# A change to a kernel

A Trainium2 kernel in raw Bass. Each change is traced through the code before it is run; then its result is given, and at the end why.

## The inputs

From the reference program:

~~~python
kernel_name = 'mk_audio_tower_d1_tok_aud1d1024_r4_9935ac'
~~~

The reference program's inputs, by name, type and shape:

~~~text
x: float32 [64, 4000]
L0_tok_W: float32 [256, 256]
L0_tok_b: float32 [256]
L0_attn_W_qkv: float32 [256, 768]
L0_attn_b_qkv: float32 [768]
L0_attn_W_out: float32 [256, 256]
L0_attn_b_out: float32 [256]
L0_ffn_w_gate: float32 [256, 8]
L0_ffn_w_expert: float32 [256, 256]
L0_ffn_b_expert: float32 [256]
~~~

## The kernel

This version passes the check below.

~~~python
from contextlib import ExitStack
import concourse.bass as bass
from concourse import mybir
F32 = mybir.dt.float32
BF16 = mybir.dt.bfloat16
ALU = mybir.AluOpType
ACT = mybir.ActivationFunctionType
AX = mybir.AxisListType
BATCH, SAMPLES = 64, 4000
FRAME, HOP, HID = 256, 64, 256
HEADS, HD = 16, 16
EXPERTS, CAPACITY = 8, 100
TOK = (SAMPLES - FRAME) // HOP + 1
BLOCKS = TOK + 2
PAIRS = BATCH // 2
HALF = 64
P = 128
KC = HID // P
HG = HEADS // KC
HP = HEADS // 2
EPS = 1e-5
class Pair:
    def __init__(self, i, c):
        self.static = isinstance(i, int)
        self.i, self.c = i, c
        self.n = UNROLL * i + c
        self.par = c % 2
        self.half = UNROLL // 2 * i + c // 2
    def exists(self):
        return not self.static or 0 <= self.n < PAIRS
    def __add__(self, k):
        return Pair(self.i, self.c + k)
    def __sub__(self, k):
        return Pair(self.i, self.c - k)
UNROLL = 2
LOOP_FROM, LOOP_TO = 6, PAIRS - 6
FIRST_STEP, LAST_STEP = -6, PAIRS + 1
def steps(eng, step):
    for t in range(FIRST_STEP, LOOP_FROM):
        step(Pair(0, t))
    with eng.Fori(0, (LOOP_TO - LOOP_FROM) // UNROLL) as i:
        for k in range(UNROLL):
            step(Pair(i, LOOP_FROM + k))
    for t in range(LOOP_TO, LAST_STEP + 1):
        step(Pair(0, t))
def after(eng, sem, pair, each=1):
    if pair.exists():
        eng.wait_ge(sem, (pair.n + 1) * each)
def after_latest(eng, *events):
    for sem, pair, each in events:
        if pair.exists():
            after(eng, sem, pair, each)
            return
def after_dma(eng, sems, pair, count):
    if pair.exists():
        eng.wait_ge(sems[pair.par], (pair.half + 1) * 16 * count)
def audio_tower(nc, x, tok_w, tok_b, w_qkv, b_qkv, w_out, b_out, w_gate, w_expert, b_expert,
                window, ident_in, order_in, out):
    with ExitStack() as ctx:
        def sb(name, shape, dt=F32):
            return ctx.enter_context(nc.sbuf_tensor(name, shape, dt))
        def ps(name, shape, dt=F32):
            return ctx.enter_context(nc.psum_tensor(name, shape, dt))
        def sem(name):
            return ctx.enter_context(nc.semaphore(name))
        ident = sb("ident", [P, P])
        order_f = sb("order_f", [P, 2 * P + EXPERTS])
        order = sb("order", [P, 2 * P], BF16)
        rank = order_f[:, 2 * P:2 * P + EXPERTS]
        win = sb("win", [P, KC])
        wtok = sb("wtok", [P, KC, HID])
        wqkv = sb("wqkv", [P, KC, 3 * HID])
        wout = sb("wout", [P, KC, HID])
        wffn = sb("wffn", [P, KC, HID + EXPERTS])
        tokb = sb("tokb", [P, HID])
        expb = sb("expb", [P, HID])
        outb = sb("outb", [P, HID])
        qkvb = sb("qkvb", [P, 3 * KC])
        qkb, vb = qkvb[:, 0:2 * KC], qkvb[:, 2 * KC:3 * KC]
        vb_wide = sb("vb_wide", [P, KC, P])
        sums_of = sb("sums_of", [P, 2 * HD])
        eps = sb("eps", [P, 1])
        half_exp = sb("half_exp", [P, 1])
        blk = [sb(f"blk{j}", [P, P]) for j in range(2)]
        blkT = [sb(f"blkT{j}", [P, P + 4]) for j in range(2)]
        h = [sb(f"h{j}", [P, HID]) for j in range(2)]
        xn = [sb(f"xn{j}", [P, HID]) for j in range(2)]
        xnT = [sb(f"xnT{j}", [P, KC, P]) for j in range(2)]
        qk = [sb(f"qk{j}", [P, 2 * KC, P]) for j in range(2)]
        kdiag = [sb(f"kdiag{j}", [P, KC * 2, HG, TOK]) for j in range(2)]
        vdiag = [sb(f"vdiag{j}", [P, 2, HP, 2 * HD]) for j in range(2)]
        top = [sb(f"top{j}", [P, HEADS]) for j in range(2)]
        shifted = [sb(f"shifted{j}", [P, HEADS, TOK]) for j in range(2)]
        prob = [sb(f"prob{j}", [P, HEADS, HALF]) for j in range(2)]
        probT = [sb(f"probT{j}", [P, HP, P]) for j in range(2)]
        rsum = [sb(f"rsum{j}", [P, KC, P]) for j in range(2)]
        attT = [sb(f"attT{j}", [P, KC, P]) for j in range(2)]
        h2 = [sb(f"h2_{j}", [P, HID]) for j in range(2)]
        xn2 = [sb(f"xn2_{j}", [P, HID]) for j in range(2)]
        xn2T = [sb(f"xn2T{j}", [P, KC, P]) for j in range(2)]
        y_raw = [sb(f"y_raw{j}", [P, HID + EXPERTS]) for j in range(2)]
        y = [sb(f"y{j}", [P, HID]) for j in range(2)]
        res = [sb(f"res{j}", [P, HID]) for j in range(2)]
        stat = [[sb(f"stat{l}_{j}", [P, 6]) for j in range(2)] for l in range(2)]
        mv = [[sb(f"mv{l}_{j}", [P, 2]) for j in range(2)] for l in range(2)]
        veps = [[sb(f"veps{l}_{j}", [P, 1]) for j in range(2)] for l in range(2)]
        rstd = [[sb(f"rstd{l}_{j}", [P, 1]) for j in range(2)] for l in range(2)]
        resid = sb("resid", [P, PAIRS * HID])
        gtop = [sb(f"gtop{j}", [P, 1]) for j in range(2)]
        glog = [sb(f"glog{j}", [P, EXPERTS]) for j in range(2)]
        gexp = [sb(f"gexp{j}", [P, EXPERTS]) for j in range(2)]
        gsum = [sb(f"gsum{j}", [P, 1]) for j in range(2)]
        gate = [sb(f"gate{j}", [P, 1]) for j in range(2)]
        ghit = [sb(f"ghit{j}", [P, EXPERTS]) for j in range(2)]
        gbest = [sb(f"gbest{j}", [P, 1]) for j in range(2)]
        mask = [sb(f"mask{j}", [P, EXPERTS], BF16) for j in range(2)]
        place = [sb(f"place{j}", [P, EXPERTS]) for j in range(2)]
        keep8 = [sb(f"keep8_{j}", [P, EXPERTS]) for j in range(2)]
        kept = [sb(f"kept{j}", [P, 1]) for j in range(2)]
        weight = [sb(f"weight{j}", [P, 1]) for j in range(2)]
        carry = sb("carry", [P, EXPERTS])
        ps_s = ps("ps_s", [P, KC, 512])
        ps_pT = ps("ps_pT", [P, HP, P])
        ps_qk = ps("ps_qk", [P, 2 * KC, P])
        ps_t = ps("ps_t", [P, 512])
        ps_p = ps("ps_p", [P, 512])
        ps_o = ps("ps_o", [P, 2, KC, P])
        s_w_tok = sem("s_w_tok")
        s_w_qkv = sem("s_w_qkv")
        s_w_out = sem("s_w_out")
        s_w_ffn = sem("s_w_ffn")
        s_blocks = [sem(f"s_blocks{j}") for j in range(2)]
        s_kdiag = [sem(f"s_kdiag{j}") for j in range(2)]
        s_stored = [sem(f"s_stored{j}") for j in range(2)]
        s_zeroed = sem("s_zeroed")
        s_wtok = sem("s_wtok")
        s_order = sem("s_order")
        s_vb_wide = sem("s_vb_wide")
        s_vb_mm = sem("s_vb_mm")
        s_outb = sem("s_outb")
        blkT_done = sem("blkT_done")
        tok_done = sem("tok_done")
        xnT_done = sem("xnT_done")
        qk_done = sem("qk_done")
        v_done = sem("v_done")
        score_done = sem("score_done")
        pT_done = sem("pT_done")
        pv_done = sem("pv_done")
        out_done = sem("out_done")
        xn2T_done = sem("xn2T_done")
        ffn_done = sem("ffn_done")
        count_done = sem("count_done")
        blkT_ready = sem("blkT_ready")
        xnT_ready = sem("xnT_ready")
        v_ready = sem("v_ready")
        prob_ready = sem("prob_ready")
        pT_ready = sem("pT_ready")
        xn2T_ready = sem("xn2T_ready")
        gsum_ready = sem("gsum_ready")
        qk_ready = sem("qk_ready")
        y_raw_ready = sem("y_raw_ready")
        h_ready = sem("h_ready")
        stat_ready = [sem(f"stat_ready{l}") for l in range(2)]
        mv_ready = [sem(f"mv_ready{l}") for l in range(2)]
        xn_ready = sem("xn_ready")
        top_ready = sem("top_ready")
        shifted_ready = sem("shifted_ready")
        rsum_ready = sem("rsum_ready")
        att_ready = sem("att_ready")
        h2_ready = sem("h2_ready")
        xn2_ready = sem("xn2_ready")
        gtop_ready = sem("gtop_ready")
        glog_ready = sem("glog_ready")
        ghit_ready = sem("ghit_ready")
        gbest_ready = sem("gbest_ready")
        mask_ready = sem("mask_ready")
        gate_ready = sem("gate_ready")
        place_ready = sem("place_ready")
        kept_ready = sem("kept_ready")
        weight_ready = sem("weight_ready")
        carry_ready = sem("carry_ready")
        res_ready = sem("res_ready")
        veps_ready = [sem(f"veps_ready{l}") for l in range(2)]
        rstd_ready = [sem(f"rstd_ready{l}") for l in range(2)]
        resid_ready = sem("resid_ready")
        y_ready = sem("y_ready")
        block = ctx.enter_context(nc.Block())
        def row(v):
            return bass.AP(tensor=v.tensor, offset=v.offset, ap=[[0, P], [1, v.shape[0]]])
        @block.sync
        def _(sp):
            loads = [
                (s_w_tok, wtok[:], tok_w.rearrange("(c p) n -> p c n", p=P)),
                (s_w_tok, ident[:], ident_in),
                (s_w_tok, win[:], window),
                (s_w_tok, tokb[:], row(tok_b)),
                (s_w_qkv, wqkv[:], w_qkv.rearrange("(c p) n -> p c n", p=P)),
                (s_w_qkv, qkvb[:], b_qkv),
                (s_w_out, wout[:], w_out.rearrange("(c p) n -> p c n", p=P)),
                (s_w_out, outb[:], row(b_out)),
                (s_w_ffn, wffn[:, :, 0:HID], w_expert.rearrange("(c p) n -> p c n", p=P)),
                (s_w_ffn, wffn[:, :, HID:], w_gate.rearrange("(c p) n -> p c n", p=P)),
                (s_w_ffn, expb[:], row(b_expert)),
                (s_w_ffn, order_f[:], order_in),
            ]
            def load_blocks(u):
                after(sp, blkT_done, u - 2)
                for b in range(2):
                    src = x[0:1, 0:P]
                    src = bass.AP(tensor=src.tensor, offset=(2 * u.n + b) * SAMPLES, ap=[[HOP, BLOCKS], [1, P]])
                    sp.dma_start(blk[u.par][HALF * b:HALF * b + BLOCKS, :], src).then_inc(s_blocks[u.par], 16)
            def spread_k(u):
                after(sp, qk_ready, u, 2 * KC)
                for hh in range(HG):
                    rows = slice(HD * hh, HD * hh + HD)
                    src = qk[u.par][rows, KC:2 * KC, :].rearrange("p c (b n) -> p (c b) n", b=2)[:, :, 0:TOK]
                    sp.dma_start(kdiag[u.par][rows, :, hh, :], src).then_inc(s_kdiag[u.par], 16)
            def store(u):
                after(sp, res_ready, u)
                for b in range(2):
                    dst = bass.AP(tensor=out.tensor, offset=(2 * u.n + b) * TOK * HID, ap=[[HID, TOK], [1, HID]])
                    sp.dma_start(dst, res[u.par][HALF * b:HALF * b + TOK, :]).then_inc(s_stored[u.par], 16)
            sp.wait_ge(s_zeroed, 1)
            first = True
            def step(t):
                nonlocal first
                if (t - 2).exists():
                    store(t - 2)
                if (t + 2).exists():
                    if t.static and t.n == -2:
                        sp.wait_ge(s_zeroed, 2)
                    spread_k(t + 2)
                if (t + 6).exists():
                    load_blocks(t + 6)
                if first:
                    for landed, dst, src in loads:
                        sp.dma_start(dst, src).then_inc(landed, 16)
                    first = False
            steps(sp, step)
            for j in range(2):
                sp.wait_ge(s_stored[j], PAIRS // 2 * 2 * 16)
        @block.gpsimd
        def _(pool):
            for t_ in blk:
                last = nc.gpsimd.memset(t_[:], 0.0)
            last.then_inc(s_zeroed, 1)
            for t_ in kdiag:
                last = nc.gpsimd.memset(t_[:], 0.0)
            last.then_inc(s_zeroed, 1)
            nc.gpsimd.memset(eps[:], EPS)
            nc.gpsimd.memset(half_exp[:], -0.5)
            for t_ in blkT + vdiag + prob + attT + [carry, sums_of]:
                last = nc.gpsimd.memset(t_[:], 0.0)
            last.then_inc(s_zeroed, 1)
            pool.wait_ge(s_zeroed, 3)
            def inverse_deviation(l, u):
                after(pool, mv_ready[l], u)
                nc.gpsimd.tensor_tensor(veps[l][u.par][:], mv[l][u.par][:, 1:2], eps[:], ALU.add).then_inc(veps_ready[l], 1)
                after(pool, veps_ready[l], u)
                nc.gpsimd.tensor_tensor(rstd[l][u.par][:], veps[l][u.par][:], half_exp[:], ALU.pow).then_inc(rstd_ready[l], 1)
            def attention_residual(u):
                if u.static and u.n == 0:
                    pool.wait_ge(s_outb, 1)
                after(pool, h_ready, u)
                nc.gpsimd.tensor_tensor(resid[:, bass.ds(u.n * HID, HID)], h[u.par][:], outb[:], ALU.add).then_inc(resid_ready, 1)
            def expert_bias(u):
                after(pool, y_raw_ready, u)
                after(pool, res_ready, u - 2)
                nc.gpsimd.tensor_tensor(y[u.par][:], y_raw[u.par][:, 0:HID], expb[:], ALU.add).then_inc(y_ready, 1)
            def step(t):
                if (t - 2).exists():
                    expert_bias(t - 2)
                if (t - 1).exists():
                    inverse_deviation(1, t - 1)
                if (t + 3).exists():
                    inverse_deviation(0, t + 3)
                    attention_residual(t + 3)
            steps(pool, step)
        @block.scalar
        def _(act):
            act.wait_ge(s_zeroed, 3)
            def transposed_xn2(u):
                after(act, xn2T_done, u)
                after(act, ffn_done, u - 2)
                nc.scalar.copy(xn2T[u.par][:], ps_t[:, 0:HID]).then_inc(xn2T_ready, 1)
            def exponentials(u):
                after(act, pT_done, u - 2, KC)
                for g in range(KC):
                    act.wait_ge(shifted_ready, u.n * KC + g + 1)
                    part = slice(g * HG, (g + 1) * HG)
                    nc.scalar.activation(prob[u.par][:, part, 0:TOK], shifted[u.par][:, part, :], ACT.Exp).then_inc(prob_ready, 1)
            def values(u):
                after(act, v_done, u)
                after(act, pv_done, u - 2)
                for r in range(2):
                    rows = slice(HALF * r, HALF * r + HALF)
                    nc.scalar.copy(vdiag[u.par][rows, :, :, HD * r:HD * r + HD],
                                   ps_t[rows, 0:HID].rearrange("k (b p d) -> k b p d", b=2, d=HD)).then_inc(v_ready, 1)
            def queries_keys(u):
                after(act, qk_done, u)
                after(act, score_done, u - 2)
                after_dma(act, s_kdiag, u - 2, HG)
                for m in range(2 * KC):
                    nc.scalar.activation(qk[u.par][:, m, :], ps_qk[:, m, :], ACT.Identity, bias=qkb[:, m:m + 1]).then_inc(qk_ready, 1)
            def expert(u):
                after(act, ffn_done, u)
                after(act, y_ready, u - 2)
                after(act, glog_ready, u - 2)
                nc.scalar.copy(y_raw[u.par][:], ps_p[:, 0:HID + EXPERTS]).then_inc(y_raw_ready, 1)
            def gate_sum(u):
                after(act, glog_ready, u)
                nc.scalar.activation(gexp[u.par][:], glog[u.par][:], ACT.Exp, accum_out=gsum[u.par][:]).then_inc(gsum_ready, 1)
            def transposed_blocks(u):
                after(act, blkT_done, u)
                after(act, tok_done, u - 2)
                nc.scalar.copy(blkT[u.par][:, 0:P], ps_t[:, 0:P]).then_inc(blkT_ready, 1)
            def transposed_probs(u):
                after(act, pv_done, u - 2)
                for g in range(KC):
                    if u.exists():
                        act.wait_ge(pT_done, u.n * KC + g + 1)
                    part = slice(g * HP // KC, (g + 1) * HP // KC)
                    nc.scalar.copy(probT[u.par][:, part, :], ps_pT[:, part, :]).then_inc(pT_ready, 1)
            def transposed_xn(u):
                after(act, xnT_done, u)
                after(act, v_done, u - 2)
                nc.scalar.copy(xnT[u.par][:], ps_t[:, 0:HID]).then_inc(xnT_ready, 1)
            def step(t):
                if (t + 2).exists():
                    transposed_xn(t + 2)
                if (t - 2).exists():
                    expert(t - 2)
                if t.exists():
                    exponentials(t)
                if (t + 1).exists():
                    values(t + 1)
                if (t - 2).exists():
                    gate_sum(t - 2)
                if t.exists():
                    transposed_probs(t)
                if (t + 2).exists():
                    queries_keys(t + 2)
                if (t + 4).exists():
                    transposed_blocks(t + 4)
                if (t - 1).exists():
                    transposed_xn2(t - 1)
            steps(act, step)
        @block.vector
        def _(dve):
            def window_weights():
                dve.wait_ge(s_w_tok, 4 * 16)
                for c in range(KC):
                    nc.vector.tensor_scalar(wtok[:, c, :], wtok[:, c, :], win[:, c:c + 1], None, ALU.mult).then_inc(s_wtok, 1)
            def value_bias():
                dve.wait_ge(s_w_qkv, 2 * 16)
                dve.wait_ge(s_zeroed, 3)
                for c in range(KC):
                    nc.vector.tensor_scalar(vb_wide[:, c, :], vb[:, c:c + 1].to_broadcast([P, P]), 1.0 / HID ** 0.5, None, ALU.mult).then_inc(s_vb_wide, 1)
                for r in range(2):
                    last = nc.vector.memset(sums_of[HALF * r:HALF * r + TOK, HD * r:HD * r + HD], HID ** 0.5)
                last.then_inc(s_vb_wide, 1)
            def output_bias():
                dve.wait_ge(s_w_out, 2 * 16)
                dve.wait_ge(s_vb_mm, 1)
                nc.vector.tensor_tensor(outb[:], ps_p[:, 0:HID], outb[:], ALU.add).then_inc(s_outb, 1)
            def token_order():
                dve.wait_ge(s_w_ffn, 4 * 16)
                nc.vector.tensor_copy(order[:], order_f[:, 0:2 * P]).then_inc(s_order, 1)
            def aggregate(l, u):
                nc.vector.bn_aggr(mv[l][u.par][:], stat[l][u.par][:]).then_inc(mv_ready[l], 1)
            def residual(u):
                after(dve, res_ready, u - 2)
                after(dve, out_done, u)
                after(dve, resid_ready, u)
                nc.vector.tensor_tensor(h2[u.par][:], ps_p[:, 0:HID], resid[:, bass.ds(u.n * HID, HID)], ALU.add).then_inc(h2_ready, 1)
                after(dve, h2_ready, u)
                nc.vector.bn_stats(stat[1][u.par][:], h2[u.par][:]).then_inc(stat_ready[1], 1)
            def normalize2(u):
                after(dve, rstd_ready[1], u)
                after(dve, xn2T_done, u - 2)
                nc.vector.tensor_scalar(xn2[u.par][:], h2[u.par][:], mv[1][u.par][:, 0:1], rstd[1][u.par][:], ALU.subtract, ALU.mult).then_inc(xn2_ready, 1)
            def gate_value(u):
                after(dve, gsum_ready, u)
                nc.vector.reciprocal(gate[u.par][:], gsum[u.par][:]).then_inc(gate_ready, 1)
            def queue_places(u):
                j = u.par
                after(dve, count_done, u)
                after(dve, carry_ready, u - 1)
                nc.vector.tensor_tensor(place[j][:], ps_qk[:, 0, 0:EXPERTS], carry[:], ALU.add).then_inc(place_ready, 1)
                nc.vector.tensor_tensor(carry[:], ps_qk[:, 0, EXPERTS:2 * EXPERTS], carry[:], ALU.add).then_inc(carry_ready, 1)
            def gate_weight(u):
                j = u.par
                after(dve, place_ready, u)
                nc.vector.scalar_tensor_tensor(keep8[j][:], place[j][:], float(CAPACITY), mask[j][:], ALU.is_le, ALU.mult,
                                               accum_out=kept[j][:]).then_inc(kept_ready, 1)
                after(dve, kept_ready, u)
                after(dve, gate_ready, u)
                nc.vector.tensor_tensor(weight[j][:], kept[j][:], gate[j][:], ALU.mult).then_inc(weight_ready, 1)
            def result(u):
                after(dve, weight_ready, u)
                after(dve, y_ready, u)
                after_dma(dve, s_stored, u - 2, 2)
                nc.vector.scalar_tensor_tensor(res[u.par][:], y[u.par][:], weight[u.par][:], h2[u.par][:], ALU.mult, ALU.add).then_inc(res_ready, 1)
            def maximum(u):
                after(dve, score_done, u)
                nc.vector.tensor_reduce(top[u.par][:].rearrange("q (g h) -> q g h", g=KC),
                                        ps_s[:, :, 0:HG * TOK].rearrange("q g (h k) -> q g h k", h=HG), AX.X, ALU.max).then_inc(top_ready, 1)
                after(dve, top_ready, u)
                after(dve, prob_ready, u - 2, KC)
            def shift(u, g):
                part = slice(g * HG, (g + 1) * HG)
                nc.vector.tensor_tensor(shifted[u.par][:, part, :], ps_s[:, g, 0:HG * TOK].rearrange("q (h k) -> q h k", h=HG),
                                        top[u.par][:, part].unsqueeze(2).to_broadcast([P, HG, TOK]), ALU.subtract).then_inc(shifted_ready, 1)
            def logits(u):
                j = u.par
                after(dve, y_raw_ready, u)
                nc.vector.tensor_reduce(gtop[j][:], y_raw[j][:, HID:], AX.X, ALU.max).then_inc(gtop_ready, 1)
                after(dve, gtop_ready, u)
                nc.vector.tensor_scalar(glog[j][:], y_raw[j][:, HID:], gtop[j][:], None, ALU.subtract).then_inc(glog_ready, 1)
            def best_expert(u):
                j = u.par
                after(dve, glog_ready, u)
                nc.vector.scalar_tensor_tensor(ghit[j][:], glog[j][:], 0.0, rank, ALU.is_ge, ALU.mult).then_inc(ghit_ready, 1)
                after(dve, ghit_ready, u)
                nc.vector.tensor_reduce(gbest[j][:], ghit[j][:], AX.X, ALU.max).then_inc(gbest_ready, 1)
                after(dve, gbest_ready, u)
                nc.vector.tensor_scalar(mask[j][:], rank, gbest[j][:], None, ALU.is_equal).then_inc(mask_ready, 1)
            def tokens(u):
                after(dve, tok_done, u)
                after(dve, resid_ready, u - 2)
                nc.vector.tensor_tensor(h[u.par][:], ps_p[:, 0:HID], tokb[:], ALU.add).then_inc(h_ready, 1)
                after(dve, h_ready, u)
                nc.vector.bn_stats(stat[0][u.par][:], h[u.par][:]).then_inc(stat_ready[0], 1)
            def normalize(u):
                after(dve, rstd_ready[0], u)
                after(dve, xnT_done, u - 2)
                nc.vector.tensor_scalar(xn[u.par][:], h[u.par][:], mv[0][u.par][:, 0:1], rstd[0][u.par][:], ALU.subtract, ALU.mult).then_inc(xn_ready, 1)
            def real_tokens(a):
                return a.rearrange("f c (b n) -> f c b n", b=2)[:, :, :, 0:TOK]
            def inverse_sums(u):
                after(dve, pv_done, u)
                nc.vector.reciprocal(real_tokens(rsum[u.par][:]), real_tokens(ps_o[:, 1, :, :])).then_inc(rsum_ready, 1)
            def attention_out(u):
                after(dve, rsum_ready, u)
                after(dve, out_done, u - 2)
                nc.vector.tensor_tensor(real_tokens(attT[u.par][:]), real_tokens(ps_o[:, 0, :, :]), real_tokens(rsum[u.par][:]), ALU.mult).then_inc(att_ready, 1)
            def step(t):
                if t.static and t.n == -2:
                    value_bias()
                if t.static and t.n == -1:
                    output_bias()
                    token_order()
                if (t + 2).exists():
                    normalize(t + 2)
                if (t - 1).exists():
                    inverse_sums(t - 1)
                    attention_out(t - 1)
                if t.exists():
                    maximum(t)
                    shift(t, 0)
                    shift(t, 1)
                if (t - 2).exists():
                    logits(t - 2)
                if (t - 1).exists():
                    residual(t - 1)
                    after(dve, stat_ready[1], t - 1)
                if (t - 2).exists():
                    best_expert(t - 2)
                if (t - 1).exists():
                    aggregate(1, t - 1)
                if (t + 3).exists():
                    tokens(t + 3)
                if (t - 1).exists():
                    normalize2(t - 1)
                if (t + 3).exists():
                    after(dve, stat_ready[0], t + 3)
                if (t - 2).exists():
                    gate_value(t - 2)
                if (t + 3).exists():
                    aggregate(0, t + 3)
                if (t - 2).exists():
                    queue_places(t - 2)
                    gate_weight(t - 2)
                    result(t - 2)
            window_weights()
            steps(dve, step)
        @block.tensor
        def _(pe):
            pe.wait_ge(s_w_tok, 4 * 16)
            pe.wait_ge(s_wtok, KC)
            def output_bias():
                pe.wait_ge(s_w_out, 2 * 16)
                pe.wait_ge(s_vb_wide, KC + 1)
                pe.wait_ge(h_ready, 2)
                for c in range(KC):
                    last = nc.tensor.matmul(ps_p[:, 0:HID], vb_wide[:, c, :], wout[:, c, :], start=(c == 0), stop=(c == KC - 1))
                last.then_inc(s_vb_mm, 1)
                pe.wait_ge(s_outb, 1)
                pe.wait_ge(s_order, 1)
            def transpose_blocks(u):
                after_dma(pe, s_blocks, u, 2)
                after_latest(pe, (v_ready, u - 3, 2), (xnT_ready, u - 2, 1), (blkT_ready, u - 1, 1))
                nc.tensor.transpose(ps_t[:, 0:P], blk[u.par][:], ident[:]).then_inc(blkT_done, 1)
            def tokens(u):
                after(pe, blkT_ready, u)
                after_latest(pe, (h2_ready, u - 4, 1), (h_ready, u - 1, 1))
                for c in range(KC):
                    last = nc.tensor.matmul(ps_p[:, 0:HID], blkT[u.par][:, 2 * c:2 * c + P], wtok[:, c, :], start=(c == 0), stop=(c == KC - 1))
                last.then_inc(tok_done, 1)
            def transpose_xn(u):
                after(pe, xn_ready, u)
                after_latest(pe, (xn2T_ready, u - 4, 1), (blkT_ready, u + 1, 1))
                for c in range(KC):
                    last = nc.tensor.transpose(ps_t[:, P * c:P * c + P], xn[u.par][:, P * c:P * c + P], ident[:])
                last.then_inc(xnT_done, 1)
            def queries_keys(u):
                after(pe, xnT_ready, u)
                after_latest(pe, (carry_ready, u - 5, 1), (qk_ready, u - 1, 2 * KC))
                for m in range(2 * KC):
                    for c in range(KC):
                        last = nc.tensor.matmul(ps_qk[:, m, :], wqkv[:, c, P * m:P * m + P], xnT[u.par][:, c, :], start=(c == 0), stop=(c == KC - 1))
                last.then_inc(qk_done, 1)
            def values(u):
                after_latest(pe, (xnT_ready, u + 1, 1), (xn2T_ready, u - 3, 1))
                for b in range(2):
                    for c in range(KC):
                        for r in range(2):
                            w = wqkv[:, c, 2 * HID:3 * HID].rearrange("f (p r d) -> f r p d", r=2, d=HD)[:, r]
                            last = nc.tensor.matmul(ps_t[HALF * r:HALF * r + HALF, P * b:P * b + P],
                                                    xnT[u.par][:, c, HALF * b:HALF * b + HALF], w,
                                                    start=(c == 0), stop=(c == KC - 1))
                last.then_inc(v_done, 1)
            def scores(u):
                after_dma(pe, s_kdiag, u, HG)
                after(pe, qk_ready, u, 2 * KC)
                after(pe, shifted_ready, u - 1, KC)
                for g in range(KC):
                    for b in range(2):
                        last = nc.tensor.matmul(ps_s[HALF * b:HALF * b + HALF, g, 0:HG * TOK],
                                                qk[u.par][:, g, HALF * b:HALF * b + HALF],
                                                kdiag[u.par][:, 2 * g + b, :, :].rearrange("p h k -> p (h k)"), start=True, stop=True)
                last.then_inc(score_done, 1)
            def transpose_probs(u):
                after(pe, pT_ready, u - 1, KC)
                for p in range(HP):
                    if p % (HP // KC) == 0:
                        pe.wait_ge(prob_ready, u.n * KC + p // (HP // KC) + 1)
                    last = nc.tensor.transpose(ps_pT[:, p, :], prob[u.par][:, 2 * p:2 * p + 2, :].rearrange("q h k -> q (h k)"), ident[:])
                    if p % (HP // KC) == HP // KC - 1:
                        last.then_inc(pT_done, 1)
            def weighted_values(u):
                after(pe, v_ready, u, 2)
                after(pe, att_ready, u - 1)
                quads = HP // KC
                for g in range(KC):
                    pe.wait_ge(pT_ready, u.n * KC + g + 1)
                    for b in range(2):
                        for c in range(quads):
                            p = g * quads + c
                            nc.tensor.matmul(ps_o[2 * HD * c:2 * HD * (c + 1), 0, g, HALF * b:HALF * b + HALF],
                                             vdiag[u.par][:, b, p, :], probT[u.par][:, p, HALF * b:HALF * b + HALF], start=True, stop=True)
                for c in range(quads):
                    last = nc.tensor.matmul(ps_o[2 * HD * c:2 * HD * (c + 1), 1, :, :], sums_of[:], probT[u.par][:, c::quads, :], start=True, stop=True)
                last.then_inc(pv_done, 1)
            def project(u):
                after(pe, att_ready, u)
                after_latest(pe, (y_raw_ready, u - 1, 1), (h_ready, u + 3, 1))
                for c in range(KC):
                    last = nc.tensor.matmul(ps_p[:, 0:HID], attT[u.par][:, c, :], wout[:, c, :], start=(c == 0), stop=(c == KC - 1))
                last.then_inc(out_done, 1)
            def transpose_xn2(u):
                after(pe, xn2_ready, u)
                after_latest(pe, (blkT_ready, u + 5, 1), (v_ready, u + 2, 2), (xn2T_ready, u - 1, 1))
                for c in range(KC):
                    last = nc.tensor.transpose(ps_t[:, P * c:P * c + P], xn2[u.par][:, P * c:P * c + P], ident[:])
                last.then_inc(xn2T_done, 1)
            def expert(u):
                after(pe, xn2T_ready, u)
                after_latest(pe, (h_ready, u + 4, 1), (h2_ready, u, 1))
                for c in range(KC):
                    last = nc.tensor.matmul(ps_p[:, 0:HID + EXPERTS], xn2T[u.par][:, c, :], wffn[:, c, :], start=(c == 0), stop=(c == KC - 1))
                last.then_inc(ffn_done, 1)
            def counts(u):
                after(pe, mask_ready, u)
                after_latest(pe, (qk_ready, u + 4, 2 * KC), (carry_ready, u - 1, 1))
                for c in range(2):
                    last = nc.tensor.matmul(ps_qk[:, 0, EXPERTS * c:EXPERTS * (c + 1)], order[:, P * c:P * c + P], mask[u.par][:], start=True, stop=True)
                last.then_inc(count_done, 1)
            def step(t):
                if t.static and t.n == -2:
                    pe.wait_ge(s_w_qkv, 2 * 16)
                if t.static and t.n == -1:
                    output_bias()
                if t.exists():
                    scores(t)
                if (t + 2).exists():
                    transpose_xn(t + 2)
                if (t - 2).exists():
                    expert(t - 2)
                if (t + 2).exists():
                    queries_keys(t + 2)
                if (t - 1).exists():
                    project(t - 1)
                if (t + 1).exists():
                    values(t + 1)
                if t.exists():
                    transpose_probs(t)
                if (t + 3).exists():
                    tokens(t + 3)
                if (t + 4).exists():
                    transpose_blocks(t + 4)
                if t.exists():
                    weighted_values(t)
                if (t - 2).exists():
                    counts(t - 2)
                if (t - 1).exists():
                    transpose_xn2(t - 1)
            steps(pe, step)
_INS = ["x", "L0_tok_W", "L0_tok_b", "L0_attn_W_qkv", "L0_attn_b_qkv", "L0_attn_W_out", "L0_attn_b_out",
        "L0_ffn_w_gate", "L0_ffn_w_expert", "L0_ffn_b_expert"]
def kernel(**inputs):
    import numpy as np
    import concourse.bacc as bacc
    from concourse.bass_utils import run_bass_kernel_spmd
    window = np.hanning(FRAME).astype(np.float32).reshape(KC, P).T
    ident = np.eye(P, dtype=np.float32)
    real = (np.arange(P) % HALF < TOK)[:, None]
    upto = np.arange(P)[:, None] <= np.arange(P)[None, :]
    rank = np.broadcast_to(EXPERTS - np.arange(EXPERTS), (P, EXPERTS))
    order = np.concatenate([upto & real, np.broadcast_to(real, (P, P)), rank], 1).astype(np.float32)
    inputs = dict(inputs, L0_attn_b_qkv=np.asarray(inputs["L0_attn_b_qkv"]).reshape(3 * KC, P).T)
    nc = bacc.Bacc("TRN2", target_bir_lowering=False, num_devices=1)
    arrays, args = {}, []
    consts = {"window": window, "ident": ident, "order": order}
    for name in _INS + list(consts):
        a = np.ascontiguousarray(consts[name] if name in consts else inputs[name])
        arrays[f"in_{name}"] = a
        args.append(nc.dram_tensor(f"in_{name}", a.shape, mybir.dt.from_np(a.dtype), kind="ExternalInput").ap())
    out = nc.dram_tensor("out", (BATCH, TOK, HID), F32, kind="ExternalOutput").ap()
    audio_tower(nc, *args, out)
    r = run_bass_kernel_spmd(nc, [arrays], core_ids=[0])
    return r.results[0]["out"]
~~~

## The check

Each version is built for the chip and then run in the instruction-level simulator with its race detector on. The run must end, and the outputs must be finite and agree with the reference within bounds. A version can fail by a data race, a semaphore race, a deadlock, NaN or inf, wrong values, a read of memory that it has not written, or a refusal by the build. The simulator fills memory that was never written with NaN and refuses most reads of bytes that still belong to an earlier tile. The race detector takes semaphore waits and drains, with what follows from them, as order. Queue order serves between TensorE's matmuls and transposes, except in the row-tile case below; on another engine it does not order a compute instruction's write after an earlier compute instruction's read, whatever the distance. It also counts as data races, when nothing orders them, two engines on one PSUM bank and 32-partition quadrant, reads included; two matmuls from different row tiles of one tiling mode into one bank and quadrant; and two Pool instructions in which different Q7 cores both read or both write the same 16 partitions, the cores being counted from each operand's start partition. A wait on an engine's compute instruction covers its earlier compute instructions. Most reads of SBUF or PSUM bytes last written under another tensor's name are refused, padding included.

## Change 1, to the kernel above

~~~diff
--- before.py
+++ after.py
@@ -18,6 +18,7 @@
 KC = HID // P
 HG = HEADS // KC
 HP = HEADS // 2
+VW = 2 * HD + 2
 EPS = 1e-5
 class Pair:
     def __init__(self, i, c):
@@ -78,7 +79,6 @@
         qkvb = sb("qkvb", [P, 3 * KC])
         qkb, vb = qkvb[:, 0:2 * KC], qkvb[:, 2 * KC:3 * KC]
         vb_wide = sb("vb_wide", [P, KC, P])
-        sums_of = sb("sums_of", [P, 2 * HD])
         eps = sb("eps", [P, 1])
         half_exp = sb("half_exp", [P, 1])
         blk = [sb(f"blk{j}", [P, P]) for j in range(2)]
@@ -88,12 +88,13 @@
         xnT = [sb(f"xnT{j}", [P, KC, P]) for j in range(2)]
         qk = [sb(f"qk{j}", [P, 2 * KC, P]) for j in range(2)]
         kdiag = [sb(f"kdiag{j}", [P, KC * 2, HG, TOK]) for j in range(2)]
-        vdiag = [sb(f"vdiag{j}", [P, 2, HP, 2 * HD]) for j in range(2)]
+        vdiag = [sb(f"vdiag{j}", [P, 2, HP, VW]) for j in range(2)]
         top = [sb(f"top{j}", [P, HEADS]) for j in range(2)]
         shifted = [sb(f"shifted{j}", [P, HEADS, TOK]) for j in range(2)]
         prob = [sb(f"prob{j}", [P, HEADS, HALF]) for j in range(2)]
         probT = [sb(f"probT{j}", [P, HP, P]) for j in range(2)]
-        rsum = [sb(f"rsum{j}", [P, KC, P]) for j in range(2)]
+        rsum = [sb(f"rsum{j}", [P, HP, 2]) for j in range(2)]
+        att = [sb(f"att{j}", [P, HID]) for j in range(2)]
         attT = [sb(f"attT{j}", [P, KC, P]) for j in range(2)]
         h2 = [sb(f"h2_{j}", [P, HID]) for j in range(2)]
         xn2 = [sb(f"xn2_{j}", [P, HID]) for j in range(2)]
@@ -122,9 +123,10 @@
         ps_s = ps("ps_s", [P, KC, 512])
         ps_pT = ps("ps_pT", [P, HP, P])
         ps_qk = ps("ps_qk", [P, 2 * KC, P])
-        ps_t = ps("ps_t", [P, 512])
+        ps_t = ps("ps_t", [P, 2, HID])
+        ps_xv, ps_ab = ps_t[:, 0, :], ps_t[:, 1, :]
         ps_p = ps("ps_p", [P, 512])
-        ps_o = ps("ps_o", [P, 2, KC, P])
+        ps_o = ps("ps_o", [P, HP, VW])
         s_w_tok = sem("s_w_tok")
         s_w_qkv = sem("s_w_qkv")
         s_w_out = sem("s_w_out")
@@ -146,6 +148,7 @@
         score_done = sem("score_done")
         pT_done = sem("pT_done")
         pv_done = sem("pv_done")
+        attT_done = sem("attT_done")
         out_done = sem("out_done")
         xn2T_done = sem("xn2T_done")
         ffn_done = sem("ffn_done")
@@ -155,6 +158,7 @@
         v_ready = sem("v_ready")
         prob_ready = sem("prob_ready")
         pT_ready = sem("pT_ready")
+        attT_ready = sem("attT_ready")
         xn2T_ready = sem("xn2T_ready")
         gsum_ready = sem("gsum_ready")
         qk_ready = sem("qk_ready")
@@ -249,7 +253,7 @@
             last.then_inc(s_zeroed, 1)
             nc.gpsimd.memset(eps[:], EPS)
             nc.gpsimd.memset(half_exp[:], -0.5)
-            for t_ in blkT + vdiag + prob + attT + [carry, sums_of]:
+            for t_ in blkT + vdiag + prob + [carry]:
                 last = nc.gpsimd.memset(t_[:], 0.0)
             last.then_inc(s_zeroed, 1)
             pool.wait_ge(s_zeroed, 3)
@@ -282,7 +286,7 @@
             def transposed_xn2(u):
                 after(act, xn2T_done, u)
                 after(act, ffn_done, u - 2)
-                nc.scalar.copy(xn2T[u.par][:], ps_t[:, 0:HID]).then_inc(xn2T_ready, 1)
+                nc.scalar.copy(xn2T[u.par][:], ps_xv).then_inc(xn2T_ready, 1)
             def exponentials(u):
                 after(act, pT_done, u - 2, KC)
                 for g in range(KC):
@@ -295,7 +299,11 @@
                 for r in range(2):
                     rows = slice(HALF * r, HALF * r + HALF)
                     nc.scalar.copy(vdiag[u.par][rows, :, :, HD * r:HD * r + HD],
-                                   ps_t[rows, 0:HID].rearrange("k (b p d) -> k b p d", b=2, d=HD)).then_inc(v_ready, 1)
+                                   ps_xv[rows, :].rearrange("k (b p d) -> k b p d", b=2, d=HD)).then_inc(v_ready, 1)
+            def transposed_att(u):
+                after(act, attT_done, u)
+                after(act, out_done, u - 2)
+                nc.scalar.copy(attT[u.par][:], ps_ab).then_inc(attT_ready, 1)
             def queries_keys(u):
                 after(act, qk_done, u)
                 after(act, score_done, u - 2)
@@ -313,7 +321,7 @@
             def transposed_blocks(u):
                 after(act, blkT_done, u)
                 after(act, tok_done, u - 2)
-                nc.scalar.copy(blkT[u.par][:, 0:P], ps_t[:, 0:P]).then_inc(blkT_ready, 1)
+                nc.scalar.copy(blkT[u.par][:, 0:P], ps_ab[:, 0:P]).then_inc(blkT_ready, 1)
             def transposed_probs(u):
                 after(act, pv_done, u - 2)
                 for g in range(KC):
@@ -324,12 +332,14 @@
             def transposed_xn(u):
                 after(act, xnT_done, u)
                 after(act, v_done, u - 2)
-                nc.scalar.copy(xnT[u.par][:], ps_t[:, 0:HID]).then_inc(xnT_ready, 1)
+                nc.scalar.copy(xnT[u.par][:], ps_xv).then_inc(xnT_ready, 1)
             def step(t):
                 if (t + 2).exists():
                     transposed_xn(t + 2)
                 if (t - 2).exists():
                     expert(t - 2)
+                if (t - 1).exists():
+                    transposed_att(t - 1)
                 if t.exists():
                     exponentials(t)
                 if (t + 1).exists():
@@ -356,8 +366,9 @@
                 dve.wait_ge(s_zeroed, 3)
                 for c in range(KC):
                     nc.vector.tensor_scalar(vb_wide[:, c, :], vb[:, c:c + 1].to_broadcast([P, P]), 1.0 / HID ** 0.5, None, ALU.mult).then_inc(s_vb_wide, 1)
-                for r in range(2):
-                    last = nc.vector.memset(sums_of[HALF * r:HALF * r + TOK, HD * r:HD * r + HD], HID ** 0.5)
+                for j in range(2):
+                    for r in range(2):
+                        last = nc.vector.memset(vdiag[j][HALF * r:HALF * r + TOK, :, :, 2 * HD + r], HID ** 0.5)
                 last.then_inc(s_vb_wide, 1)
             def output_bias():
                 dve.wait_ge(s_w_out, 2 * 16)
@@ -435,15 +446,15 @@
                 after(dve, rstd_ready[0], u)
                 after(dve, xnT_done, u - 2)
                 nc.vector.tensor_scalar(xn[u.par][:], h[u.par][:], mv[0][u.par][:, 0:1], rstd[0][u.par][:], ALU.subtract, ALU.mult).then_inc(xn_ready, 1)
-            def real_tokens(a):
-                return a.rearrange("f c (b n) -> f c b n", b=2)[:, :, :, 0:TOK]
             def inverse_sums(u):
                 after(dve, pv_done, u)
-                nc.vector.reciprocal(real_tokens(rsum[u.par][:]), real_tokens(ps_o[:, 1, :, :])).then_inc(rsum_ready, 1)
+                nc.vector.reciprocal(rsum[u.par][:], ps_o[:, :, 2 * HD:]).then_inc(rsum_ready, 1)
             def attention_out(u):
                 after(dve, rsum_ready, u)
-                after(dve, out_done, u - 2)
-                nc.vector.tensor_tensor(real_tokens(attT[u.par][:]), real_tokens(ps_o[:, 0, :, :]), real_tokens(rsum[u.par][:]), ALU.mult).then_inc(att_ready, 1)
+                after(dve, attT_done, u - 2)
+                nc.vector.tensor_tensor(att[u.par][:].rearrange("q (p r d) -> q p r d", p=HP, r=2),
+                                        ps_o[:, :, 0:2 * HD].rearrange("q p (r d) -> q p r d", r=2),
+                                        rsum[u.par][:].unsqueeze(3).to_broadcast([P, HP, 2, HD]), ALU.mult).then_inc(att_ready, 1)
             def step(t):
                 if t.static and t.n == -2:
                     value_bias()
@@ -499,8 +510,8 @@
                 pe.wait_ge(s_order, 1)
             def transpose_blocks(u):
                 after_dma(pe, s_blocks, u, 2)
-                after_latest(pe, (v_ready, u - 3, 2), (xnT_ready, u - 2, 1), (blkT_ready, u - 1, 1))
-                nc.tensor.transpose(ps_t[:, 0:P], blk[u.par][:], ident[:]).then_inc(blkT_done, 1)
+                after_latest(pe, (attT_ready, u - 5, 1), (blkT_ready, u - 1, 1))
+                nc.tensor.transpose(ps_ab[:, 0:P], blk[u.par][:], ident[:]).then_inc(blkT_done, 1)
             def tokens(u):
                 after(pe, blkT_ready, u)
                 after_latest(pe, (h2_ready, u - 4, 1), (h_ready, u - 1, 1))
@@ -509,9 +520,9 @@
                 last.then_inc(tok_done, 1)
             def transpose_xn(u):
                 after(pe, xn_ready, u)
-                after_latest(pe, (xn2T_ready, u - 4, 1), (blkT_ready, u + 1, 1))
-                for c in range(KC):
-                    last = nc.tensor.transpose(ps_t[:, P * c:P * c + P], xn[u.par][:, P * c:P * c + P], ident[:])
+                after_latest(pe, (xn2T_ready, u - 4, 1), (v_ready, u - 2, 2), (xnT_ready, u - 1, 1))
+                for c in range(KC):
+                    last = nc.tensor.transpose(ps_xv[:, P * c:P * c + P], xn[u.par][:, P * c:P * c + P], ident[:])
                 last.then_inc(xnT_done, 1)
             def queries_keys(u):
                 after(pe, xnT_ready, u)
@@ -526,7 +537,7 @@
                     for c in range(KC):
                         for r in range(2):
                             w = wqkv[:, c, 2 * HID:3 * HID].rearrange("f (p r d) -> f r p d", r=2, d=HD)[:, r]
-                            last = nc.tensor.matmul(ps_t[HALF * r:HALF * r + HALF, P * b:P * b + P],
+                            last = nc.tensor.matmul(ps_xv[HALF * r:HALF * r + HALF, P * b:P * b + P],
                                                     xnT[u.par][:, c, HALF * b:HALF * b + HALF], w,
                                                     start=(c == 0), stop=(c == KC - 1))
                 last.then_inc(v_done, 1)
@@ -551,28 +562,30 @@
             def weighted_values(u):
                 after(pe, v_ready, u, 2)
                 after(pe, att_ready, u - 1)
-                quads = HP // KC
                 for g in range(KC):
                     pe.wait_ge(pT_ready, u.n * KC + g + 1)
-                    for b in range(2):
-                        for c in range(quads):
-                            p = g * quads + c
-                            nc.tensor.matmul(ps_o[2 * HD * c:2 * HD * (c + 1), 0, g, HALF * b:HALF * b + HALF],
-                                             vdiag[u.par][:, b, p, :], probT[u.par][:, p, HALF * b:HALF * b + HALF], start=True, stop=True)
-                for c in range(quads):
-                    last = nc.tensor.matmul(ps_o[2 * HD * c:2 * HD * (c + 1), 1, :, :], sums_of[:], probT[u.par][:, c::quads, :], start=True, stop=True)
+                    for p in range(g * HP // KC, (g + 1) * HP // KC):
+                        for b in range(2):
+                            last = nc.tensor.matmul(ps_o[HALF * b:HALF * b + HALF, p, :], probT[u.par][:, p, HALF * b:HALF * b + HALF],
+                                                    vdiag[u.par][:, b, p, :], start=True, stop=True)
                 last.then_inc(pv_done, 1)
+            def transpose_att(u):
+                after(pe, att_ready, u)
+                after_latest(pe, (blkT_ready, u + 4, 1), (attT_ready, u - 1, 1))
+                for c in range(KC):
+                    last = nc.tensor.transpose(ps_ab[:, P * c:P * c + P], att[u.par][:, P * c:P * c + P], ident[:])
+                last.then_inc(attT_done, 1)
             def project(u):
-                after(pe, att_ready, u)
+                after(pe, attT_ready, u)
                 after_latest(pe, (y_raw_ready, u - 1, 1), (h_ready, u + 3, 1))
                 for c in range(KC):
                     last = nc.tensor.matmul(ps_p[:, 0:HID], attT[u.par][:, c, :], wout[:, c, :], start=(c == 0), stop=(c == KC - 1))
                 last.then_inc(out_done, 1)
             def transpose_xn2(u):
                 after(pe, xn2_ready, u)
-                after_latest(pe, (blkT_ready, u + 5, 1), (v_ready, u + 2, 2), (xn2T_ready, u - 1, 1))
-                for c in range(KC):
-                    last = nc.tensor.transpose(ps_t[:, P * c:P * c + P], xn2[u.par][:, P * c:P * c + P], ident[:])
+                after_latest(pe, (v_ready, u + 2, 2), (xn2T_ready, u - 1, 1))
+                for c in range(KC):
+                    last = nc.tensor.transpose(ps_xv[:, P * c:P * c + P], xn2[u.par][:, P * c:P * c + P], ident[:])
                 last.then_inc(xn2T_done, 1)
             def expert(u):
                 after(pe, xn2T_ready, u)
@@ -597,6 +610,8 @@
                     transpose_xn(t + 2)
                 if (t - 2).exists():
                     expert(t - 2)
+                if (t - 1).exists():
+                    transpose_att(t - 1)
                 if (t + 2).exists():
                     queries_keys(t + 2)
                 if (t - 1).exists():
~~~

### Trace

1. Hunks in order.
   - `VW = 34` is added and `sums_of` goes.
   - `vdiag` widens to [P,2,HP,34]. `rsum` becomes [P,8,2]. `att` [P,256] is new.
   - `ps_t` becomes [P,2,256] with views `ps_xv` (first half) and `ps_ab` (second half). `ps_o` becomes [P,8,34].
   - Semaphores `attT_done` and `attT_ready` are new.
   - The Pool memset list loses `attT` and `sums_of`.
   - ACT: xn, xn2 and values copies read `ps_xv`, block copies read `ps_ab`, and `transposed_att` is new, placed after `expert`.
   - DVE: ones-like columns go into `vdiag`. `inverse_sums` and `attention_out` now work with queries on partitions and write `att`.
   - PE: waits change in `transpose_blocks`, `transpose_xn` and `transpose_xn2`. `weighted_values` is rewritten, `transpose_att` is new, and `project` waits on `attT_ready`.

2. PSUM layout. `ps_s` is 2 × 512 fp32, two banks. `ps_pT` is 8 × 128 = 1024 fp32, two banks. `ps_qk` is 512 fp32, one bank. `ps_t` is 2 × 256 = 512 fp32 = 2048 bytes, one bank. `ps_p` is one bank, and `ps_o` is 8 × 34 = 272 fp32 = 1088 bytes, inside one bank. Everything ahead of `ps_t` is a whole number of banks, so both halves of `ps_t` lie in a single bank. The Trainium skill's PSUM page says that two engines on one bank and quadrant collide even at disjoint columns, reads included. So `ps_xv` and `ps_ab` still need mutual order between PE writes and ACT reads.

3. `vdiag` columns. Does each new column have a writer before its first read? Pool zeroes the whole tile and raises `s_zeroed` to 3. DVE waits for 3, then writes `vdiag[j][HALF * r:HALF * r + TOK, :, :, 2 * HD + r]` with 16. The last memset increments `s_vb_wide` to KC+1, and PE waits for that in `output_bias` at t = -1, before `weighted_values(0)` at t = 0. ACT's copies touch columns 0 to 31 only. Padding rows of columns 32 and 33 stay zero. Closed by `pe.wait_ge(s_vb_wide, KC + 1)`.

4. Attention arithmetic. The stationary operand `probT[:, p, 64b:64b+64]` is K=128, M=64, and the moving operand is 34 wide. The output is at partitions 64b, a legal column start. Columns 0–31 hold heads 2p and 2p+1, and 32–33 hold 16 times each sum. `att` in order (p r d) places head 2p+r at 32p+16r, the feature order `wout` expects, split by 128 into two transposes. Padding query rows come from zero or finite block rows and their exponentials are positive, so the reciprocal is finite. Values appear right.

5. `att` and `attT` reuse. `attention_out(u)` waits for `attT_done` of u-2 before rewriting its slot. `transposed_att(u)` waits for `out_done` of u-2. `project(u)` waits for `attT_ready` of u. `attT` is written whole, all 256 columns, so its removed memset is not needed. The next `weighted_values` still waits for `att_ready` of u-1 before overwriting `ps_o`.

6. Does the new chain deadlock? In step t PE runs `transpose_xn(t+2)`, `expert(t-2)`, `transpose_att(t-1)`, then `queries_keys(t+2)`. ACT runs `transposed_xn(t+2)`, `expert(t-2)`, `transposed_att(t-1)` in the same order. DVE's `attention_out(t-1)` needs `pv_done(t-1)` from PE step t-1. `transpose_att(t-1)` needs `blkT_ready` of t+3, made in ACT step t-1. No cycle shows.

7. Now the `ps_t` bank. The old `transpose_xn` waited with `(blkT_ready, u + 1, 1)`, covering ACT's copy of the block transpose that PE issued in the step before. The new list is `(xn2T_ready, u - 4, 1), (v_ready, u - 2, 2), (xnT_ready, u - 1, 1)`. Does anything else order that copy before the transpose?

8. First trips. At t = -4 PE issues `transpose_blocks(0)`. At t = -3 it runs `tokens(0)`, which waits for `blkT_ready` ≥ 1, then `transpose_blocks(1)`, which writes `ps_ab`. ACT then runs `nc.scalar.copy(blkT[u.par][:, 0:P], ps_ab[:, 0:P])` for u = 1 and raises `blkT_ready` to 2. At t = -2 PE comes to `transpose_xn(0)`: `after(pe, xn_ready, u)` needs 1, and `after_latest` has pairs -4, -2 and -1, none of which exists, so nothing is waited for. PE then writes `ps_xv` on all four quadrants of the same bank.

9. Could `xn_ready` ≥ 1 carry the missing order? Its chain is `normalize(0)`, `rstd_ready[0]` on Pool, `mv_ready[0]`, `bn_stats`, `h_ready`, `tok_done` of 0, `blkT_ready` ≥ 1. None of these needs `blkT_ready` ≥ 2. The DVE preamble at t = -2, `value_bias`, waits only for loads and `s_zeroed`. PE's first wait for `blkT_ready` ≥ 2 is in `tokens(1)`, later in step -2 than `transpose_xn(0)`. The ACT read of block 1 and the PE write of xn 0 are therefore unordered in one bank and quadrant.

10. A middle trip, t = 10. `transpose_xn(12)` waits for `xn2T_ready` of pair 8, which ACT raises at the end of step 9, after `transposed_blocks(13)` in step 9. ACT's queue is strict FIFO, and a wait on its later instruction covers the earlier ones, so this read is covered in steady state. The gap in step 8 belongs to the prologue, where that pair does not exist.

11. The new neighbour in steady state. `transpose_att(9)` writes `ps_ab` in step 10, after `transpose_xn(12)` in the same PE step. It waits for `att_ready` of 9 and `blkT_ready` of 13. ACT's `transposed_xn(12)` reads `ps_xv` in step 10, after `blkT_ready` of 13 was raised. Does `expert(8)` close this? It waits for `xn2T_ready` of 8, raised in ACT step 9, and `h_ready` of 12. `attention_out(9)` depends on `pv_done(9)`, not on `xnT_ready` of 12. PE's wait for `xnT_ready` of 12 is in `queries_keys(12)`, after `transpose_att(9)`. So every middle trip also leaves ACT reading one half while PE may write the other.

12. The converse pair. `values(11)` in step 10 writes `ps_xv` after `queries_keys(12)` and `project(9)`. `project` waits for `attT_ready` of 9, so that ACT read is finished. `transpose_blocks(14)` in step 10 writes `ps_ab` with waits on `attT_ready` of 9 only, while ACT's `values(11)` copy may still read `ps_xv`: the old `v_ready` entry is gone as well, and `v_ready` of 11 is first waited for in `weighted_values(11)`. This is another unordered pair.

13. Weighing. Layout, values, first writes and waits for the new buffers hold up. The split treats halves of one 2 KiB bank as independent. The first unordered pair is `transpose_xn(0)` against ACT's copy of block 1, and it recurs as `transpose_att` against `transposed_xn` in every middle step. The forecast is a data race reported as a PSUM bank conflict.

Verdict before the run: it fails with a data race (chance of passing: 4 in 100).

### Result

The version failed with a data race.

~~~text
PsumBankConflict: PSUM bank conflict (core 0): PE WRITE(ps_t) and the earlier Activation READ(ps_t) both use PSUM bank 5, partitions 0-31, and nothing orders them: the earlier instruction is Activation instruction #2 and engine PE is only synchronized with Activation instructions through #1.
Prior Instruction I-601 : ACT TensorCopy wait:S[blkT_done]>=2 out=[dt.float32@blkT1_set:[[132, 128], [1, 128]]] in=[dt.float32@ps_t_set+256:[[512, 128], [1, 128]]]  update:S[blkT_ready]++1
Current Instruction I-2033 :  PE Matmult wait:S[xn_ready]>=1 out=[dt.float32@ps_t_set:[[512, 128], [1, 128]]] in=[dt.float32@ident_set:[[128, 128], [1, 128]], dt.float32@xn0_set:[[256, 128], [1, 128]]] start_tensor_calc=True stop_tensor_calc=True is_transpose=True tile_size=(128, 128) tile_position=(0, 0) 
~~~

## Trying a fix

Steps 8 and 9 found this: PE I-2033 is `transpose_xn(0)`, and Activation I-601 is block 1's copy with `blkT_done` 2, in bank 5. Steps 11 and 12 name two siblings; `transpose_xn2` lost its `blkT_ready` entry likewise. Each writer needs the bank's previous copy, whichever half.

~~~diff
--- before.py
+++ after.py
@@ -511,5 +511,5 @@
             def transpose_blocks(u):
                 after_dma(pe, s_blocks, u, 2)
-                after_latest(pe, (attT_ready, u - 5, 1), (blkT_ready, u - 1, 1))
+                after_latest(pe, (v_ready, u - 3, 2), (xnT_ready, u - 2, 1), (blkT_ready, u - 1, 1))
                 nc.tensor.transpose(ps_ab[:, 0:P], blk[u.par][:], ident[:]).then_inc(blkT_done, 1)
             def tokens(u):
@@ -521,5 +521,5 @@
             def transpose_xn(u):
                 after(pe, xn_ready, u)
-                after_latest(pe, (xn2T_ready, u - 4, 1), (v_ready, u - 2, 2), (xnT_ready, u - 1, 1))
+                after_latest(pe, (xn2T_ready, u - 4, 1), (blkT_ready, u + 1, 1))
                 for c in range(KC):
                     last = nc.tensor.transpose(ps_xv[:, P * c:P * c + P], xn[u.par][:, P * c:P * c + P], ident[:])
@@ -572,5 +572,5 @@
             def transpose_att(u):
                 after(pe, att_ready, u)
-                after_latest(pe, (blkT_ready, u + 4, 1), (attT_ready, u - 1, 1))
+                after_latest(pe, (xnT_ready, u + 3, 1), (xn2T_ready, u - 1, 1))
                 for c in range(KC):
                     last = nc.tensor.transpose(ps_ab[:, P * c:P * c + P], att[u.par][:, P * c:P * c + P], ident[:])
@@ -584,5 +584,5 @@
             def transpose_xn2(u):
                 after(pe, xn2_ready, u)
-                after_latest(pe, (v_ready, u + 2, 2), (xn2T_ready, u - 1, 1))
+                after_latest(pe, (blkT_ready, u + 5, 1), (v_ready, u + 2, 2), (xn2T_ready, u - 1, 1))
                 for c in range(KC):
                     last = nc.tensor.transpose(ps_xv[:, P * c:P * c + P], xn2[u.par][:, P * c:P * c + P], ident[:])
~~~

PE writes the bank in the order xn, att, values, blocks, xn2, and ACT copies in that order, so each wait names the preceding copy. `values` is covered by `queries_keys` and `project`; the last trips of `transpose_xn2` by `project`. The added waits point only backwards in that order, so no cycle is expected. The remaining risk is a hidden fault in the new `ps_o` layout or its access patterns, which looks small. Chance of passing: 88 in 100.

The patched version passed the check.

The pass confirms the restored order in the simulator; the patched version was not run on a chip. The run tested the four waits only together, so none is proven alone. The patch cures the fault and keeps the whole layout. What it takes away is writing one half while the other is copied, which in one bank and quadrant is the fault itself. Moving `transpose_att` behind `queries_keys`, which waits for `xnT_ready`, would be another place for that pair only.

## Why change 1 failed

The deciding rule is stated by the check and by the Trainium skill's PSUM page: two engines on one bank and 32-partition quadrant conflict even at disjoint columns. Before the change, `(blkT_ready, u + 1, 1)` in `transpose_xn` kept this order.

A run on a chip could go wrong too: on overlap the PSUM page gives `PSUM_COLLISION` and mostly wrong data for the reader. Not run on a chip.

The trace in hindsight. Steps 8 and 9 decided it and name the reported pair; bank 5 agrees with step 2's layout.

Step 12 is false twice. "first waited for in `weighted_values(11)`": `transpose_xn2(9)`, at the end of step 10, already waits through `(v_ready, u + 2, 2)`, u + 2 = 11. "waits on `attT_ready` of 9 only": `after_dma(pe, s_blocks, u, 2)` also stands there. Its finding survives, since `transpose_blocks(14)` comes before `transpose_xn2(9)` and the DMA wait does not cover ACT's copy.

The trace missed a further pair: `transpose_xn2` against the block copy of the same step, which `(blkT_ready, u + 5, 1)` had ordered.

The message does not name the pairs of steps 11 and 12. The patched version orders both, with `(xnT_ready, u + 3, 1)` and `(v_ready, u - 3, 2)`. Its pass bears out the arithmetic of step 4 in the simulator. It also bears out step 6: the patched version keeps the instruction order and asks for at least as much order, and it still ends.

To carry over. When one PSUM bank is split into named column ranges, any two accesses by different engines to one 32-partition quadrant of it still need an order, reads included, whichever range each touches. A wait may be dropped only where another wait, or what follows from one, keeps that order. Check the prologue trips too, where an `after_latest` list may have no existing pair.
